# A change to a kernel

A Trainium2 kernel in raw Bass. Each change is traced through the code before it is run; then its result is given, and at the end why.

## The inputs

From the reference program:

~~~python
kernel_name = 'mk_adaln_attn_ffn_d1_seqx_r8_38aae3'
~~~

The reference program's inputs, by name, type and shape:

~~~text
x: float32 [8, 128, 128]
fside_BxS_0: float32 [8, 128]
cond_1024: float32 [8, 128]
L0_attn_Wq: float32 [128, 128]
L0_attn_bq: float32 [128]
L0_attn_Wk: float32 [128, 128]
L0_attn_bk: float32 [128]
L0_attn_Wv: float32 [128, 128]
L0_attn_bv: float32 [128]
L0_attn_Wo: float32 [128, 128]
L0_attn_bo: float32 [128]
L0_cond2_weight: float32 [1, 128, 128, 1]
L0_ffn_ln_w: float32 [128]
L0_ffn_ln_b: float32 [128]
L0_ffn_router_w: float32 [128, 8]
L0_ffn_gate_w: float32 [8, 128, 256]
L0_ffn_up_w: float32 [8, 128, 256]
L0_ffn_down_w: float32 [8, 256, 128]
L0_ffn_sh_gate: float32 [128, 256]
L0_ffn_sh_up: float32 [128, 256]
L0_ffn_sh_down: float32 [256, 128]
~~~

## The kernel

This version passes the check below. Parts that the changes do not touch are left out, as marked.

~~~python
from contextlib import ExitStack
import numpy as np
import concourse.bass as bass
from concourse import mybir
F32 = mybir.dt.float32
BF16 = mybir.dt.bfloat16
F16 = mybir.dt.float16
I32 = mybir.dt.int32
U32 = mybir.dt.uint32
ALU = mybir.AluOpType
ACT = mybir.ActivationFunctionType
AX = mybir.AxisListType
P = 128
B = 8
H = 16
HD = P // H
HG = 4
G = H // HG
PARTS = 3
HB = B // 2
E = 8
FF = 256
FC = FF // P
NT = 512
BLOCKS = B + E - 1
ROW = P + 1
AHEAD = 2
P_SCALE = 2.0 ** 14
RING = 3
STEPS = 31
MU = 0.1
TOL = 1e-9
EPS = 1e-12
LN_EPS = 1e-5
DN_EPS = 1e-8
def adaln_attn_ffn(nc, x, xT, r, c, wqT, wkT, wvT, woT, bias_cols, bo, modT, router, gate_up, down, zero_row, slot_rows,
                   slot_outs, out):
    with ExitStack() as ctx:
        def sb(name, shape, dt=F32):
            return ctx.enter_context(nc.sbuf_tensor(name, shape, dt))
        def sem(name):
            return ctx.enter_context(nc.semaphore(name))
# ... lines 43 to 50 left out
        cols = sb("cols", [P, 5])
        bo_row = sb("bo_row", [P, P])
        modT_sb = sb("modT_sb", [P, P])
        router_sb = sb("router_sb", [P, E])
        gu_sb = sb("gu_sb", [P, E + 1, 2 * FF])
        down_sb = sb("down_sb", [P, E + 1, FC, P])
        ident = sb("ident", [P, P])
# ... lines 58 to 64 left out
        order = sb("order", [P, E])
# ... lines 66 to 68 left out
        before = sb("before", [P, E, E])
# ... lines 70 to 91 left out
        kT_head = sb("kT_head", [P, HG, B, P])
# ... lines 93 to 102 left out
        x2 = sb("x2", [P, B, P])
# ... lines 104 to 107 left out
        h_sb = sb("h_sb", [P, B, P])
        stats = sb("stats", [P, B, 6])
        mv = sb("mv", [P, B, 2])
        rstd = sb("rstd", [P, B])
        rows = sb("rows", [P, B, ROW])
        xfT = sb("xfT", [P, B, P])
        best = sb("best", [P, B])
# ... lines 115 to 127 left out
        slot_index = sb("slot_index", [P, B], U32)
# ... lines 129 to 133 left out
        block_rows = sb("block_rows", [P, BLOCKS, ROW])
        rowsT = sb("rowsT", [P, 2, P])
        silu = sb("silu", [P, 2, FF])
        hmid = sb("hmid", [P, 2, FF])
        hmidT = sb("hmidT", [P, 2, FC * P])
        block_out = sb("block_out", [P, BLOCKS, P])
        routed = sb("routed", [P, B, P])
        y_sb = sb("y_sb", [P, B, P])
        bank = [ctx.enter_context(nc.psum_tensor(f"bank{i}", [P, 512], F32)) for i in range(8)]
        xt_in = sem("xt_in")
# ... lines 144 to 146 left out
        ffn_in = sem("ffn_in")
# ... lines 148 to 160 left out
        dispatch_made = sem("dispatch_made")
# ... lines 162 to 196 left out
        h_mm = sem("h_mm")
        h_ready = sem("h_ready")
        stats_done = sem("stats_done")
        act_tail = sem("act_tail")
        dn_mm = sem("dn_mm")
        ln_mm = sem("ln_mm")
        ln_sb = sem("ln_sb")
        logit_mm = sem("logit_mm")
        score_exp = sem("score_exp")
        hot_ready = sem("hot_ready")
        rank_mm = sem("rank_mm")
        zeroed = sem("zeroed")
        dispatch_step = sem("dispatch_step")
        slot_ready = sem("slot_ready")
        expert_ready = sem("expert_ready")
        score_ready = sem("score_ready")
        scattered = sem("scattered")
        first_rows_in = sem("first_rows_in")
        rows_in = sem("rows_in")
        sh_mm = sem("sh_mm")
        sh_silu_done = sem("sh_silu_done")
        sh_hmid_ready = sem("sh_hmid_ready")
        sh_out_mm = sem("sh_out_mm")
        rest_ready = sem("rest_ready")
        base_ready = sem("base_ready")
# ... lines 222 to 224 left out
        up_mm = sem("up_mm")
        silu_done = sem("silu_done")
        hmid_ready = sem("hmid_ready")
        hmidT_mm = sem("hmidT_mm")
        hmidT_ready = sem("hmidT_ready")
        down_mm = sem("down_mm")
        block_out_ready = sem("block_out_ready")
        outs_stored = sem("outs_stored")
        gathered = [sem(f"gathered_{b}") for b in range(B)]
        y_ready = sem("y_ready")
        out_done = sem("out_done")
        block = ctx.enter_context(nc.Block())
        N_SMALL = 4
        N_W = 6
        TAIL = 16
        def due(t, lag):
            b, rest = divmod(t - lag, G)
            return b if rest == 0 and 0 <= b < B else None
        def evac(act, t):
            act.wait_ge(pt_mm, t + 1)
            if t >= RING:
                act.wait_ge(o_mm, t - RING + 1)
                act.wait_ge(split_done, t - RING + 1)
            nc.scalar.activation(probsT16[:, t % RING, 0], bank[2 + t % 2][:], ACT.Copy, scale=P_SCALE).then_inc(pt_ready, 1)
            nc.scalar.activation(probsT[:, t % RING], bank[2 + t % 2][:], ACT.Copy, scale=P_SCALE).then_inc(pt_ready, 1)
        def upper(ap):
            return ap.bitcast(BF16)[..., 1::2]
        @block.sync
        def _(sp):
            sp.dma_start(x_sb[:], x.rearrange("b n m -> n b m")).then_inc(x_in, 16)
            for t, s in ((r_sb, r), (c_sb, c), (cols, bias_cols), (modT_sb, modT)):
                sp.dma_start(t[:], s).then_inc(small_in, 16)
            for t, s in ((wqT_sb, wqT), (wkT_sb, wkT), (wvT_sb, wvT), (woT_sb, woT), (router_sb, router)):
                sp.dma_start(t[:], s).then_inc(w_in, 16)
            sp.dma_start(bo_row[:], bo.partition_broadcast(P)).then_inc(w_in, 16)
            sp.dma_start(gu_sb[:], gate_up).then_inc(ffn_in, 16)
            sp.dma_start(down_sb[:], down).then_inc(ffn_in, 16)
            sp.dma_start(slot_rows, zero_row.partition_broadcast(BLOCKS * P)).then_inc(zeroed, 16)
            sp.wait_ge(scattered, 16 * B)
            for j in range(BLOCKS):
                sp.dma_start(block_rows[:, j, :], slot_rows[P * j:P * j + P, :]).then_inc(
                    first_rows_in if j < AHEAD else rows_in, 16)
            for j in range(BLOCKS):
                sp.wait_ge(block_out_ready, j + 1)
                sp.dma_start(slot_outs[P * j:P * j + P, :], block_out[:, j, :]).then_inc(outs_stored, 16)
            for b in range(B):
                sp.wait_ge(y_ready, b + 1)
                sp.dma_start(out[b], y_sb[:, b, :]).then_inc(out_done, 16)
            sp.wait_ge(out_done, 16 * B)
        @block.gpsimd
        def _(pool):
            g = nc.gpsimd
            g.memset(ident[:], 0.0).then_inc(pool_step, 1)
            g.memset(head_of[:], 1.0).then_inc(pool_step, 1)
            g.memset(u_prev[:], 1.0).then_inc(pool_step, 1)
            g.memset(ones[:], 1.0).then_inc(const_made, 1)
            g.memset(ones_bf[:], 1.0).then_inc(const_made, 1)
            pool.wait_ge(pool_step, 3)
            g.affine_select(out=ident[:], in_=ident[:], compare_op=ALU.not_equal, fill=1.0, base=0,
                            pattern=[[-1, P]], channel_multiplier=1).then_inc(const_made, 1)
            g.affine_select(out=head_of[:], in_=head_of[:], compare_op=ALU.is_ge, fill=0.0, base=0,
                            pattern=[[-HD, H]], channel_multiplier=1).then_inc(pool_step, 1)
            pool.wait_ge(pool_step, 4)
            g.affine_select(out=head_of[:], in_=head_of[:], compare_op=ALU.is_ge, fill=0.0, base=HD - 1,
# ... lines 289 to 296 left out
            with g.Fori(0, STEPS) as i:
# ... lines 298 to 306 left out
                pool.sem_inc(flags_open, 1)
                g.tensor_scalar(moved[:], u_diff[:], TOL * TOL, None, ALU.is_gt).then_inc(moved_ready, 1)
            g.memset(v9[:, 0], 1.0).then_inc(const2_made, 1)
            g.iota(order[:], pattern=[[-1, E]], base=E, channel_multiplier=0,
                   allow_small_or_imprecise_dtypes=True).then_inc(const2_made, 1)
            pool.wait_ge(w_in, 16 * N_W)
            for b in range(B):
                g.tensor_tensor(x_sb[:, b, :], x_sb[:, b, :], bo_row[:], ALU.add).then_inc(mod_ready, 1)
                g.tensor_scalar(wmodT[:, b, :], modT_sb[:], c_sb[:, b:b + 1], float(P) ** -0.5, ALU.mult,
                                ALU.mult).then_inc(mod_ready, 1)
            g.iota(fills[:], pattern=[[P, B]], base=0, channel_multiplier=0,
                   allow_small_or_imprecise_dtypes=True).then_inc(dispatch_made, 1)
            g.iota(block_no[:], pattern=[[1, BLOCKS]], base=0, channel_multiplier=0,
                   allow_small_or_imprecise_dtypes=True).then_inc(dispatch_made, 1)
            g.memset(tri[:], 1.0).then_inc(pool_step, 1)
            g.memset(upto[:], 1.0).then_inc(pool_step, 1)
            g.memset(before[:], float(P)).then_inc(pool_step, 1)
            pool.wait_ge(pool_step, base + 3 * STEPS + 3)
            g.affine_select(out=tri[:], in_=tri[:], compare_op=ALU.is_ge, fill=0.0, base=-1,
                            pattern=[[1, P]], channel_multiplier=-1).then_inc(dispatch_made, 1)
            g.affine_select(out=upto[:], in_=upto[:], compare_op=ALU.is_ge, fill=0.0, base=0,
                            pattern=[[1, E], [-1, E]], channel_multiplier=0).then_inc(dispatch_made, 1)
            g.affine_select(out=before[:], in_=before[:], compare_op=ALU.is_ge, fill=0.0, base=-1,
                            pattern=[[1, E], [-1, E]], channel_multiplier=0).then_inc(dispatch_made, 1)
            for t in range(B * G):
                pool.wait_ge(pt_ready, 2 * t + 2)
                if t >= RING:
                    pool.wait_ge(o_mm, t - RING + 1)
                g.tensor_tensor(probsT16[:, t % RING, 1], probsT[:, t % RING], probsT16[:, t % RING, 0],
                                ALU.subtract).then_inc(split_done, 1)
            pool.wait_ge(zeroed, 16)
            pool.wait_ge(score_ready, 1)
            pool.wait_ge(slot_ready, 1)
            for b in range(B):
                g.indirect_dma_start(out=slot_rows, out_offset=bass.IndirectOffsetOnAxis(slot_index[:, b:b + 1], 0),
                                     in_=rows[:, b, :], in_offset=None).then_inc(scattered, 16)
            g.tensor_tensor(y_sb[:], x2[:], h_sb[:], ALU.add).then_inc(rest_ready, 1)
            pool.wait_ge(outs_stored, 16 * BLOCKS)
            for b in range(B):
                g.indirect_dma_start(out=routed[:, b, :], out_offset=None, in_=slot_outs,
                                     in_offset=bass.IndirectOffsetOnAxis(slot_index[:, b:b + 1], 0)
                                     ).then_inc(gathered[b], 16)
        @block.scalar
        def _(act):
            act.dma_start(xT_sb[:], xT.rearrange("b m n -> m b n")).then_inc(xt_in, 16)
            for b in range(B):
                act.wait_ge(x_in, 16)
                nc.scalar.activation(kr[:, 0, b, :], x_sb[:, b, :], ACT.Exp, scale=-1.0 / MU,
                                     accum_out=rowsum[:, b:b + 1]).then_inc(exp_done, 1)
            for b in range(B):
                act.wait_ge(xt_in, 16)
                nc.scalar.activation(kcT[:, 0, b, :], xT_sb[:, b, :], ACT.Exp, scale=-1.0 / MU).then_inc(exp_done, 1)
            act.wait_ge(norm_in, 1)
            nc.scalar.activation(dnorm[:], dnorm[:], ACT.Sqrt).then_inc(norm_sqrt, 1)
            act.wait_ge(bias_made, 2)
            for half in range(2):
                act.wait_ge(proj_mm, 2 * half + 1)
# ... lines 364 to 366 left out
            for t in range(B * G + TAIL):
# ... lines 368 to 375 left out
                if b is not None:
                    act.wait_ge(oT_mm, b + 1)
                    if b:
                        act.wait_ge(y_mm, b)
                    nc.scalar.activation(oT_sb[:], bank[5][:, 0:P], ACT.Identity, bias=cols[:, 2:3]).then_inc(oT_ready, 1)
                b = due(t, 13)
                if b is not None:
                    act.wait_ge(h_mm, b + 1)
                    if b == 0:
                        act.wait_ge(bias_made, 3)
                    nc.scalar.activation(h_sb[:, b, :], bank[6][:, 0:P], ACT.Copy,
                                         scale=dnorm[:, b:b + 1]).then_inc(h_ready, 1)
            act.wait_ge(ln_sb, 1)
            nc.scalar.activation(rstd[:], mv[:, :, 1], ACT.Sqrt).then_inc(act_tail, 1)
            act.wait_ge(ln_sb, 2 + 2 * B + 1)
            nc.scalar.activation(score[:], best[:], ACT.Exp, scale=-1.0).then_inc(score_exp, 1)
            for k in range(2 * FC):
                act.wait_ge(sh_mm, 2 * k + 1)
                if k >= 2:
                    act.wait_ge(sh_hmid_ready, k - 1)
                nc.scalar.activation(sh_silu[:, k % 2], bank[2 + k % 2][:], ACT.Silu).then_inc(sh_silu_done, 1)
            for s in range(BLOCKS + 2):
                j = s
                if j < BLOCKS:
                    act.wait_ge(gate_mm, j + 1)
                    if j >= 2:
                        act.wait_ge(hmid_ready, j - 1)
                    nc.scalar.activation(silu[:, j % 2], bank[2 + j % 2][:, 0:FF], ACT.Silu,
                                         scale=block_rows[:, j, P:P + 1]).then_inc(silu_done, 1)
                j = s - 2
                if j >= 0:
                    act.wait_ge(down_mm, j + 1)
                    nc.scalar.activation(block_out[:, j, :], bank[7][:, 0:P], ACT.Copy).then_inc(block_out_ready, 1)
                j = s - 1
                if 0 <= j < BLOCKS:
                    act.wait_ge(hmidT_mm, j + 1)
                    if j >= 2:
                        act.wait_ge(down_mm, j - 1)
                    nc.scalar.activation(hmidT[:, j % 2], bank[6][:, 0:FC * P], ACT.Copy).then_inc(hmidT_ready, 1)
        @block.tensor
        def _(pe):
            mm = nc.tensor.matmul
            pe.wait_ge(const_made, 3)
            pe.wait_ge(exp_done, B)
            mm(bank[0][:, 0:B], ones[:], rowsum[:], start=True, stop=True).then_inc(total_mm, 1)
            pe.wait_ge(mod_ready, 2)
            mm(bank[5][:, 0:B], mod_sq[:], c_sq[:], start=True, stop=True).then_inc(dn_mm, 1)
            pe.wait_ge(kernels_made, 2)
            def products(i, out, matrix, side, ready, done):
                for k in reversed(range(PARTS)):
                    pe.wait_ge(ready, i * PARTS + (PARTS - k))
                    for b in range(B):
                        last = mm(out[:, PARTS * b:PARTS * b + PARTS - k], upper(matrix[:, k, b, :]),
                                  upper(inv[:, side, 0:PARTS - k, b:b + 1]).rearrange("p k b -> p (k b)"),
                                  start=(k == PARTS - 1 and b == 0), stop=(k == 0), skip_group_check=True)
                last.then_inc(done, 1)
# ... lines 432 to 454 left out
            def scores(t):
                b, q = divmod(t, G)
                if t >= 2:
                    pe.wait_ge(shift_done, t - 1)
                mm(bank[t % 2][:], qT_group[:, q, b, :], kT_head[:, :, b, :], start=True, stop=True).then_inc(s_mm, 1)
            def transposes(t):
                pe.wait_ge(prob_done, t + 1)
                if t >= 2:
                    pe.wait_ge(pt_ready, 2 * (t - 1))
                for hh in range(HG):
                    last = nc.tensor.transpose(bank[2 + t % 2][:, P * hh:P * hh + P], probs[:, t % 2, hh, :], ident[:])
                last.then_inc(pt_mm, 1)
# ... lines 467 to 483 left out
            for t in range(B * G + TAIL):
# ... lines 485 to 491 left out
                if b is not None:
                    pe.wait_ge(o_ready, b + 1)
                    if b:
                        pe.wait_ge(x2_ready, b)
                    nc.tensor.transpose(bank[5][:, 0:P], o_sb[:], ident[:]).then_inc(oT_mm, 1)
                b = due(t, 10)
                if b is not None:
                    pe.wait_ge(oT_ready, b + 1)
                    mm(bank[5][:, 0:P], oT_sb[:], woT_sb[:], start=True, stop=True).then_inc(y_mm, 1)
                b = due(t, 12)
                if b is not None:
# ... lines 503 to 505 left out
                    if b:
                        pe.wait_ge(h_ready, b)
                    mm(bank[6][:, 0:P], wmodT[:, b, :], x2[:, b, :], start=True, stop=True).then_inc(h_mm, 1)
            for b in range(B):
                pe.wait_ge(ln_sb, 2 + b + 1)
                if b >= 2:
                    pe.wait_ge(ln_sb, 2 + B + b - 1)
                nc.tensor.transpose(bank[b % 2][:, 0:P], rows[:, b, 0:P], ident[:]).then_inc(ln_mm, 1)
            for b in range(B):
                pe.wait_ge(ln_sb, 2 + B + b + 1)
                last = mm(bank[7][:, E * b:E * b + E], xfT[:, b, :], router_sb[:], start=True, stop=True)
            last.then_inc(logit_mm, 1)
            pe.wait_ge(ffn_in, 32)
            def shared(k):
                half, ch = divmod(k, FC)
                src = xfT[:, HB * half:HB * half + HB, :]
                if k >= 2:
                    pe.wait_ge(sh_silu_done, k - 1)
                    pe.wait_ge(sh_hmid_ready, k - 1)
                mm(bank[2 + k % 2][:], gu_sb[:, E, P * ch:P * ch + P], src, start=True, stop=True).then_inc(sh_mm, 1)
                mm(bank[4 + k % 2][:], gu_sb[:, E, FF + P * ch:FF + P * ch + P], src,
                   start=True, stop=True).then_inc(sh_mm, 1)
            shared(0)
            pe.wait_ge(hot_ready, 1)
            pe.wait_ge(dispatch_made, 5)
            hot = one_hot[:].rearrange("p b e -> p (b e)")
            mm(bank[0][:, 0:B * E], tri[:], hot, start=True, stop=False, skip_group_check=True)
            for k in range(1, B):
                mm(bank[0][:, E * k:B * E], ones_bf[:], hot[:, 0:E * (B - k)], start=False, stop=(k == B - 1),
                   skip_group_check=True)
            for b in range(B):
                last = mm(bank[1][:, 0:E], ones_bf[:], one_hot[:, b, :], start=(b == 0), stop=(b == B - 1))
            last.then_inc(rank_mm, 1)
            for k in range(1, 2 * FC):
                shared(k)
            for half in range(2):
                pe.wait_ge(sh_hmid_ready, FC * (half + 1))
                for b in range(HB):
                    for ch in range(FC):
                        last = mm(bank[6 + half][:, P * b:P * b + P], sh_hmid[:, half, ch, P * b:P * b + P],
                                  down_sb[:, E, ch, :], start=(ch == 0), stop=(ch == FC - 1))
                last.then_inc(sh_out_mm, 1)
            pe.wait_ge(expert_ready, 1)
            _, expert_of = nc.values_load_multi_w_load_instructions(
                expert_index[0:1, :], engines=[mybir.EngineType.PE], min_val=0, max_val=E - 1,
                skip_runtime_bounds_check_because="the kernel takes the minimum with E - 1 of a count")
            pe.wait_ge(slot_ready, 1)
            pe.wait_ge(first_rows_in, 16 * AHEAD)
            for s in range(BLOCKS + 3):
                j = s
                if j < BLOCKS:
                    if j == AHEAD:
                        pe.wait_ge(rows_in, 16 * (BLOCKS - AHEAD))
                    if j >= 2:
                        pe.wait_ge(rowsT_ready, j - 1)
                    nc.tensor.transpose(bank[j % 2][:, 0:P], block_rows[:, j, 0:P], ident[:]).then_inc(rowsT_mm, 1)
                j = s - 1
                if 0 <= j < BLOCKS:
                    pe.wait_ge(rowsT_ready, j + 1)
                    if j >= 2:
                        pe.wait_ge(silu_done, j - 1)
                    elif j == 0:
                        pe.wait_ge(sh_silu_done, 2 * FC)
                    mm(bank[2 + j % 2][:, 0:FF], rowsT[:, j % 2], gu_sb[:, bass.ds(expert_of[j], 1), 0:FF],
                       start=True, stop=True).then_inc(gate_mm, 1)
                    if j >= 2:
                        pe.wait_ge(hmid_ready, j - 1)
# ... lines 573 to 594 left out
        def _(dve):
            v = nc.vector
            count = [0]
            def done(ins):
                count[0] += 1
                ins.then_inc(dve_step, 1)
                dve.wait_ge(dve_step, count[0])
# ... lines 602 to 687 left out
            dve.wait_ge(v_ready, 2)
            v.tensor_tensor(v9[:, 1], v9[:, 0], upper(v9[:, 0]), ALU.subtract).then_inc(v_parts, 1)
            dve.wait_ge(v_parts, 1)
            v.tensor_tensor(v9[:, 2], v9[:, 1], upper(v9[:, 1]), ALU.subtract).then_inc(v_parts, 1)
            def row_max(t):
                dve.wait_ge(s_mm, t + 1)
                v.tensor_reduce(neg_max[:, t % 2], bank[t % 2][:].rearrange("p (h k) -> p h k", h=HG), AX.X, ALU.max,
                                negate=True).then_inc(max_done, 1)
            def shift(t):
                dve.wait_ge(max_done, t + 1)
                if t >= 2:
                    dve.wait_ge(prob_done, t - 1)
                v.tensor_tensor(shifted[:, t % 2], bank[t % 2][:].rearrange("p (h k) -> p h k", h=HG),
                                neg_max[:, t % 2].unsqueeze(2).broadcast_to([P, HG, P]), ALU.add).then_inc(shift_done, 1)
            for t in range(B * G + TAIL):
                if t < B * G:
                    row_max(t)
                b = due(t, 7)
                if b is not None:
                    dve.wait_ge(o_mm, G * (b + 1))
                    v.tensor_reduce(o9[:], bank[4 + 3 * (b % 2)][:, 0:PARTS * H * (HD + 1)]
                                    .rearrange("p (h k d) -> p h d k", h=H, k=PARTS), AX.X, ALU.add).then_inc(o9_ready, 1)
                b = due(t, 8)
                if b is not None:
                    dve.wait_ge(o9_ready, b + 1)
                    v.reciprocal(inv_den[:], o9[:, :, HD]).then_inc(den_ready, 1)
                b = due(t, 15)
                if b is not None:
# ... lines 716 to 718 left out
                if b is not None:
                    dve.wait_ge(y_mm, b + 1)
                    if b == 0:
                        dve.wait_ge(mod_ready, 2 + 2 * B)
                    v.tensor_tensor(x2[:, b, :], bank[5][:, 0:P], x_sb[:, b, :], ALU.add).then_inc(x2_ready, 1)
                if t < B * G:
                    shift(t)
                b = due(t, 8)
                if b is not None:
                    dve.wait_ge(den_ready, b + 1)
                    if b:
                        dve.wait_ge(oT_mm, b)
                    v.tensor_tensor(o_sb[:].rearrange("p (h d) -> p h d", h=H), o9[:, :, 0:HD],
                                    inv_den[:].unsqueeze(2).broadcast_to([P, H, HD]), ALU.mult).then_inc(o_ready, 1)
            dve.wait_ge(stats_done, B)
            for b in range(B):
                last = v.bn_aggr(mv[:, b, :], stats[:, b, :])
            done(last)
            v.tensor_scalar(mv[:, :, 1], mv[:, :, 1], LN_EPS, None, ALU.add).then_inc(ln_sb, 1)
            dve.wait_ge(act_tail, 1)
            v.reciprocal(rstd[:], rstd[:]).then_inc(ln_sb, 1)
            dve.wait_ge(ln_sb, 2)
            for b in range(B):
                v.tensor_scalar(rows[:, b, 0:P], h_sb[:, b, :], mv[:, b, 0:1], rstd[:, b:b + 1], ALU.subtract,
                                ALU.mult).then_inc(ln_sb, 1)
            for b in range(B):
                dve.wait_ge(ln_mm, b + 1)
                v.tensor_scalar(xfT[:, b, :], bank[b % 2][:, 0:P], cols[:, 3:4], cols[:, 4:5], ALU.mult,
                                ALU.add).then_inc(ln_sb, 1)
            logits = bank[7][:, 0:B * E].rearrange("p (b e) -> p b e", b=B)
            dve.wait_ge(logit_mm, 1)
            v.tensor_reduce(best[:], logits, AX.X, ALU.max).then_inc(ln_sb, 1)
            dve.wait_ge(ln_sb, 2 + 2 * B + 1)
            done(v.tensor_tensor(hit[:], logits, best[:].unsqueeze(2).broadcast_to([P, B, E]), ALU.is_equal))
            done(v.tensor_tensor(hit2[:], hit[:], order[:].unsqueeze(1).broadcast_to([P, B, E]), ALU.mult))
            done(v.tensor_reduce(first[:], hit2[:], AX.X, ALU.max))
# ... lines 755 to 757 left out
            done(v.tensor_scalar(score[:], score[:], 1.0, None, ALU.add))
            v.reciprocal(rows[:, :, P], score[:]).then_inc(score_ready, 1)
            dve.wait_ge(rank_mm, 1)
            done(v.tensor_tensor(used[:], bank[1][:, 0:E].unsqueeze(2).broadcast_to([P, E, B]),
# ... lines 762 to 777 left out
            done(v.tensor_reduce(block_expert[:], passed[:], AX.X, ALU.add))
            v.tensor_scalar(expert_index[:], block_expert[:], float(E - 1), None, ALU.min).then_inc(expert_ready, 1)
            for k in range(2 * FC):
                dve.wait_ge(sh_silu_done, k + 1)
                dve.wait_ge(sh_mm, 2 * k + 2)
                v.tensor_tensor(sh_hmid[:, k // FC, k % FC], bank[4 + k % 2][:], sh_silu[:, k % 2],
                                ALU.mult).then_inc(sh_hmid_ready, 1)
            def to_features(j):
                dve.wait_ge(rowsT_mm, j + 1)
                if j >= 2:
                    dve.wait_ge(up_mm, j - 1)
                v.tensor_scalar(rowsT[:, j % 2], bank[j % 2][:, 0:P], cols[:, 3:4], cols[:, 4:5], ALU.mult,
                                ALU.add).then_inc(rowsT_ready, 1)
            dve.wait_ge(rest_ready, 1)
            for half in range(2):
                dve.wait_ge(sh_out_mm, half + 1)
                v.tensor_tensor(y_sb[:, HB * half:HB * half + HB, :], bank[6 + half][:].rearrange("p (b t) -> p b t", b=HB),
                                y_sb[:, HB * half:HB * half + HB, :], ALU.add).then_inc(base_ready, 1)
            to_features(0)
            for j in range(BLOCKS):
                if j + 1 < BLOCKS:
                    to_features(j + 1)
                dve.wait_ge(silu_done, j + 1)
                dve.wait_ge(up_mm, j + 1)
                if j >= 2:
                    dve.wait_ge(hmidT_mm, j - 1)
                v.scalar_tensor_tensor(hmid[:, j % 2], bank[4 + j % 2][:, 0:FF], block_rows[:, j, P:P + 1],
                                       silu[:, j % 2], ALU.mult, ALU.mult).then_inc(hmid_ready, 1)
            dve.wait_ge(base_ready, 2)
            for b in range(B):
                dve.wait_ge(gathered[b], 16)
                v.tensor_tensor(y_sb[:, b, :], routed[:, b, :], y_sb[:, b, :], ALU.add).then_inc(y_ready, 1)
def kernel(**inputs):
    import concourse.bacc as bacc
    from concourse.bass_utils import run_bass_kernel_spmd
    a = {k: np.asarray(t) for k, t in inputs.items()}
    gate_up = np.concatenate([np.concatenate([a["L0_ffn_gate_w"], a["L0_ffn_up_w"]], axis=2),
                              np.concatenate([a["L0_ffn_sh_gate"], a["L0_ffn_sh_up"]], axis=1)[None]])
    down = np.concatenate([a["L0_ffn_down_w"], a["L0_ffn_sh_down"][None]])
    laid = {
        "x": a["x"],
        "xT": a["x"].transpose(0, 2, 1),
        "r": a["fside_BxS_0"].T,
        "c": a["cond_1024"].T,
        "wqT": a["L0_attn_Wq"].T,
        "wkT": a["L0_attn_Wk"].T,
        "wvT": a["L0_attn_Wv"].T,
        "woT": a["L0_attn_Wo"].T,
        "bias_cols": np.stack([a["L0_attn_bq"], a["L0_attn_bk"], a["L0_attn_bv"], a["L0_ffn_ln_w"],
                               a["L0_ffn_ln_b"]], axis=1),
        "bo": a["L0_attn_bo"],
        "modT": a["L0_cond2_weight"][0, :, :, 0].T,
        "router": a["L0_ffn_router_w"],
        "gate_up": gate_up.transpose(1, 0, 2),
        "down": down.reshape(E + 1, FC, P, P).transpose(2, 0, 1, 3),
        "zero_row": np.zeros(ROW, np.float32),
    }
    laid = {f"{k}_dram": np.ascontiguousarray(t) for k, t in laid.items()}
    nc = bacc.Bacc("TRN2", target_bir_lowering=False, num_devices=1)
    args = [nc.dram_tensor(k, t.shape, mybir.dt.from_np(t.dtype), kind="ExternalInput").ap() for k, t in laid.items()]
    args.append(nc.dram_tensor("slot_rows_dram", (BLOCKS * P, ROW), F32, kind="Internal").ap())
    args.append(nc.dram_tensor("slot_outs_dram", (BLOCKS * P, P), F32, kind="Internal").ap())
    args.append(nc.dram_tensor("out_dram", (B, P, P), F32, kind="ExternalOutput").ap())
    adaln_attn_ffn(nc, *args)
    got = run_bass_kernel_spmd(nc, [laid], core_ids=[0])
    return got.results[0]["out_dram"]
~~~

## The check

Each version is built for the chip and then run in the instruction-level simulator with its race detector on. The run must end, and the outputs must be finite and agree with the reference within bounds. A version can fail by a data race, a semaphore race, a deadlock, NaN or inf, wrong values, a read of memory that it has not written, or a refusal by the build. The simulator fills memory that was never written with NaN and refuses most reads of bytes that still belong to an earlier tile.

## Change 1, to the kernel above

~~~diff
--- before.py
+++ after.py
@@ -23,8 +23,8 @@
 FC = FF // P
 NT = 512
 BLOCKS = B + E - 1
-ROW = P + 1
-AHEAD = 2
+ROW = P + 2
+FETCH = 3
 P_SCALE = 2.0 ** 14
 RING = 3
 STEPS = 31
@@ -33,8 +33,8 @@
 EPS = 1e-12
 LN_EPS = 1e-5
 DN_EPS = 1e-8
-def adaln_attn_ffn(nc, x, xT, r, c, wqT, wkT, wvT, woT, bias_cols, bo, modT, router, gate_up, down, zero_row, slot_rows,
-                   slot_outs, out):
+def adaln_attn_ffn(nc, x, xT, r, c, wqT, wkT, wvT, woT, bias_cols, bo, modT, router, gate_up, down, empty_rows, zero_row,
+                   slot_rows, slot_base, out):
     with ExitStack() as ctx:
         def sb(name, shape, dt=F32):
             return ctx.enter_context(nc.sbuf_tensor(name, shape, dt))
@@ -136,8 +136,10 @@
         silu = sb("silu", [P, 2, FF])
         hmid = sb("hmid", [P, 2, FF])
         hmidT = sb("hmidT", [P, 2, FC * P])
-        block_out = sb("block_out", [P, BLOCKS, P])
-        routed = sb("routed", [P, B, P])
+        of_blocks = kT_head[:].rearrange("p h b t -> p (h b) t")
+        block_base = of_blocks[:, 0:BLOCKS]
+        block_out = of_blocks[:, BLOCKS:2 * BLOCKS]
+        token_index = sb("token_index", [P, BLOCKS], U32)
         y_sb = sb("y_sb", [P, B, P])
         bank = [ctx.enter_context(nc.psum_tensor(f"bank{i}", [P, 512], F32)) for i in range(8)]
         xt_in = sem("xt_in")
@@ -197,10 +199,14 @@
         h_mm = sem("h_mm")
         h_ready = sem("h_ready")
         stats_done = sem("stats_done")
-        act_tail = sem("act_tail")
+        var_ready = sem("var_ready")
+        root_done = sem("root_done")
+        rstd_ready = sem("rstd_ready")
+        normed = sem("normed")
+        xfT_ready = sem("xfT_ready")
+        best_ready = sem("best_ready")
         dn_mm = sem("dn_mm")
         ln_mm = sem("ln_mm")
-        ln_sb = sem("ln_sb")
         logit_mm = sem("logit_mm")
         score_exp = sem("score_exp")
         hot_ready = sem("hot_ready")
@@ -211,8 +217,10 @@
         expert_ready = sem("expert_ready")
         score_ready = sem("score_ready")
         scattered = sem("scattered")
-        first_rows_in = sem("first_rows_in")
-        rows_in = sem("rows_in")
+        rows_in = [sem(f"rows_in_{g}") for g in range(BLOCKS // FETCH)]
+        base_scattered = sem("base_scattered")
+        base_in = sem("base_in")
+        token_ready = sem("token_ready")
         sh_mm = sem("sh_mm")
         sh_silu_done = sem("sh_silu_done")
         sh_hmid_ready = sem("sh_hmid_ready")
@@ -229,17 +237,18 @@
         hmidT_ready = sem("hmidT_ready")
         down_mm = sem("down_mm")
         block_out_ready = sem("block_out_ready")
-        outs_stored = sem("outs_stored")
-        gathered = [sem(f"gathered_{b}") for b in range(B)]
-        y_ready = sem("y_ready")
         out_done = sem("out_done")
         block = ctx.enter_context(nc.Block())
         N_SMALL = 4
         N_W = 6
-        TAIL = 16
+        TAIL = 12
         def due(t, lag):
             b, rest = divmod(t - lag, G)
             return b if rest == 0 and 0 <= b < B else None
+        def root(act, half):
+            bs = slice(HB * half, HB * half + HB)
+            act.wait_ge(var_ready, half + 1)
+            nc.scalar.activation(rstd[:, bs], mv[:, bs, 1], ACT.Sqrt).then_inc(root_done, 1)
         def evac(act, t):
             act.wait_ge(pt_mm, t + 1)
             if t >= RING:
@@ -259,18 +268,20 @@
             sp.dma_start(bo_row[:], bo.partition_broadcast(P)).then_inc(w_in, 16)
             sp.dma_start(gu_sb[:], gate_up).then_inc(ffn_in, 16)
             sp.dma_start(down_sb[:], down).then_inc(ffn_in, 16)
-            sp.dma_start(slot_rows, zero_row.partition_broadcast(BLOCKS * P)).then_inc(zeroed, 16)
+            for j in range(BLOCKS):
+                sp.dma_start(slot_rows[P * j:P * j + P, :], empty_rows).then_inc(zeroed, 16)
+            sp.dma_start(slot_base, zero_row.partition_broadcast(BLOCKS * P)).then_inc(zeroed, 16)
             sp.wait_ge(scattered, 16 * B)
-            for j in range(BLOCKS):
-                sp.dma_start(block_rows[:, j, :], slot_rows[P * j:P * j + P, :]).then_inc(
-                    first_rows_in if j < AHEAD else rows_in, 16)
-            for j in range(BLOCKS):
-                sp.wait_ge(block_out_ready, j + 1)
-                sp.dma_start(slot_outs[P * j:P * j + P, :], block_out[:, j, :]).then_inc(outs_stored, 16)
-            for b in range(B):
-                sp.wait_ge(y_ready, b + 1)
-                sp.dma_start(out[b], y_sb[:, b, :]).then_inc(out_done, 16)
-            sp.wait_ge(out_done, 16 * B)
+            for g in range(BLOCKS // FETCH):
+                sp.dma_start(block_rows[:, FETCH * g:FETCH * g + FETCH, :],
+                             slot_rows[P * FETCH * g:P * FETCH * (g + 1), :].rearrange("(j p) f -> p j f", p=P)
+                             ).then_inc(rows_in[g], 16)
+            sp.wait_ge(base_scattered, 16 * B)
+            for g in range(BLOCKS // FETCH):
+                sp.dma_start(block_base[:, FETCH * g:FETCH * g + FETCH, :],
+                             slot_base[P * FETCH * g:P * FETCH * (g + 1), :].rearrange("(j p) f -> p j f", p=P)
+                             ).then_inc(base_in, 16)
+            sp.wait_ge(out_done, 16 * BLOCKS)
         @block.gpsimd
         def _(pool):
             g = nc.gpsimd
@@ -318,6 +329,8 @@
                    allow_small_or_imprecise_dtypes=True).then_inc(dispatch_made, 1)
             g.iota(block_no[:], pattern=[[1, BLOCKS]], base=0, channel_multiplier=0,
                    allow_small_or_imprecise_dtypes=True).then_inc(dispatch_made, 1)
+            g.iota(rows[:, :, P + 1], pattern=[[P, B]], base=0, channel_multiplier=1,
+                   allow_small_or_imprecise_dtypes=True).then_inc(dispatch_made, 1)
             g.memset(tri[:], 1.0).then_inc(pool_step, 1)
             g.memset(upto[:], 1.0).then_inc(pool_step, 1)
             g.memset(before[:], float(P)).then_inc(pool_step, 1)
@@ -334,18 +347,24 @@
                     pool.wait_ge(o_mm, t - RING + 1)
                 g.tensor_tensor(probsT16[:, t % RING, 1], probsT[:, t % RING], probsT16[:, t % RING, 0],
                                 ALU.subtract).then_inc(split_done, 1)
-            pool.wait_ge(zeroed, 16)
+            pool.wait_ge(h_ready, B)
+            g.tensor_tensor(y_sb[:], x2[:], h_sb[:], ALU.add).then_inc(rest_ready, 1)
+            pool.wait_ge(zeroed, 16 * (BLOCKS + 1))
             pool.wait_ge(score_ready, 1)
+            pool.wait_ge(dispatch_made, 6)
             pool.wait_ge(slot_ready, 1)
             for b in range(B):
                 g.indirect_dma_start(out=slot_rows, out_offset=bass.IndirectOffsetOnAxis(slot_index[:, b:b + 1], 0),
                                      in_=rows[:, b, :], in_offset=None).then_inc(scattered, 16)
-            g.tensor_tensor(y_sb[:], x2[:], h_sb[:], ALU.add).then_inc(rest_ready, 1)
-            pool.wait_ge(outs_stored, 16 * BLOCKS)
             for b in range(B):
-                g.indirect_dma_start(out=routed[:, b, :], out_offset=None, in_=slot_outs,
-                                     in_offset=bass.IndirectOffsetOnAxis(slot_index[:, b:b + 1], 0)
-                                     ).then_inc(gathered[b], 16)
+                pool.wait_ge(base_ready, b // HB + 1)
+                g.indirect_dma_start(out=slot_base, out_offset=bass.IndirectOffsetOnAxis(slot_index[:, b:b + 1], 0),
+                                     in_=y_sb[:, b, :], in_offset=None).then_inc(base_scattered, 16)
+            pool.wait_ge(token_ready, 1)
+            for j in range(BLOCKS):
+                pool.wait_ge(block_out_ready, j + 1)
+                g.indirect_dma_start(out=out, out_offset=bass.IndirectOffsetOnAxis(token_index[:, j:j + 1], 0),
+                                     in_=block_out[:, j, :], in_offset=None).then_inc(out_done, 16)
         @block.scalar
         def _(act):
             act.dma_start(xT_sb[:], xT.rearrange("b m n -> m b n")).then_inc(xt_in, 16)
@@ -385,16 +404,17 @@
                         act.wait_ge(bias_made, 3)
                     nc.scalar.activation(h_sb[:, b, :], bank[6][:, 0:P], ACT.Copy,
                                          scale=dnorm[:, b:b + 1]).then_inc(h_ready, 1)
-            act.wait_ge(ln_sb, 1)
-            nc.scalar.activation(rstd[:], mv[:, :, 1], ACT.Sqrt).then_inc(act_tail, 1)
-            act.wait_ge(ln_sb, 2 + 2 * B + 1)
+                if t == B * G + 6:
+                    root(act, 0)
+            root(act, 1)
+            act.wait_ge(best_ready, 1)
             nc.scalar.activation(score[:], best[:], ACT.Exp, scale=-1.0).then_inc(score_exp, 1)
             for k in range(2 * FC):
                 act.wait_ge(sh_mm, 2 * k + 1)
                 if k >= 2:
                     act.wait_ge(sh_hmid_ready, k - 1)
                 nc.scalar.activation(sh_silu[:, k % 2], bank[2 + k % 2][:], ACT.Silu).then_inc(sh_silu_done, 1)
-            for s in range(BLOCKS + 2):
+            for s in range(BLOCKS + 1):
                 j = s
                 if j < BLOCKS:
                     act.wait_ge(gate_mm, j + 1)
@@ -402,10 +422,6 @@
                         act.wait_ge(hmid_ready, j - 1)
                     nc.scalar.activation(silu[:, j % 2], bank[2 + j % 2][:, 0:FF], ACT.Silu,
                                          scale=block_rows[:, j, P:P + 1]).then_inc(silu_done, 1)
-                j = s - 2
-                if j >= 0:
-                    act.wait_ge(down_mm, j + 1)
-                    nc.scalar.activation(block_out[:, j, :], bank[7][:, 0:P], ACT.Copy).then_inc(block_out_ready, 1)
                 j = s - 1
                 if 0 <= j < BLOCKS:
                     act.wait_ge(hmidT_mm, j + 1)
@@ -506,16 +522,6 @@
                     if b:
                         pe.wait_ge(h_ready, b)
                     mm(bank[6][:, 0:P], wmodT[:, b, :], x2[:, b, :], start=True, stop=True).then_inc(h_mm, 1)
-            for b in range(B):
-                pe.wait_ge(ln_sb, 2 + b + 1)
-                if b >= 2:
-                    pe.wait_ge(ln_sb, 2 + B + b - 1)
-                nc.tensor.transpose(bank[b % 2][:, 0:P], rows[:, b, 0:P], ident[:]).then_inc(ln_mm, 1)
-            for b in range(B):
-                pe.wait_ge(ln_sb, 2 + B + b + 1)
-                last = mm(bank[7][:, E * b:E * b + E], xfT[:, b, :], router_sb[:], start=True, stop=True)
-            last.then_inc(logit_mm, 1)
-            pe.wait_ge(ffn_in, 32)
             def shared(k):
                 half, ch = divmod(k, FC)
                 src = xfT[:, HB * half:HB * half + HB, :]
@@ -525,9 +531,25 @@
                 mm(bank[2 + k % 2][:], gu_sb[:, E, P * ch:P * ch + P], src, start=True, stop=True).then_inc(sh_mm, 1)
                 mm(bank[4 + k % 2][:], gu_sb[:, E, FF + P * ch:FF + P * ch + P], src,
                    start=True, stop=True).then_inc(sh_mm, 1)
+            def norm_transposes(half):
+                for b in range(HB):
+                    pe.wait_ge(normed, HB * half + b + 1)
+                    last = nc.tensor.transpose(bank[half][:, P * b:P * b + P], rows[:, HB * half + b, 0:P], ident[:])
+                last.then_inc(ln_mm, 1)
+            def logits(half):
+                pe.wait_ge(xfT_ready, half + 1)
+                for b in range(HB * half, HB * half + HB):
+                    last = mm(bank[7][:, E * b:E * b + E], xfT[:, b, :], router_sb[:], start=True, stop=True)
+                last.then_inc(logit_mm, 1)
+            pe.wait_ge(ffn_in, 32)
+            norm_transposes(0)
+            logits(0)
             shared(0)
+            norm_transposes(1)
+            logits(1)
+            shared(1)
             pe.wait_ge(hot_ready, 1)
-            pe.wait_ge(dispatch_made, 5)
+            pe.wait_ge(dispatch_made, 6)
             hot = one_hot[:].rearrange("p b e -> p (b e)")
             mm(bank[0][:, 0:B * E], tri[:], hot, start=True, stop=False, skip_group_check=True)
             for k in range(1, B):
@@ -536,7 +558,7 @@
             for b in range(B):
                 last = mm(bank[1][:, 0:E], ones_bf[:], one_hot[:, b, :], start=(b == 0), stop=(b == B - 1))
             last.then_inc(rank_mm, 1)
-            for k in range(1, 2 * FC):
+            for k in range(2, 2 * FC):
                 shared(k)
             for half in range(2):
                 pe.wait_ge(sh_hmid_ready, FC * (half + 1))
@@ -550,12 +572,11 @@
                 expert_index[0:1, :], engines=[mybir.EngineType.PE], min_val=0, max_val=E - 1,
                 skip_runtime_bounds_check_because="the kernel takes the minimum with E - 1 of a count")
             pe.wait_ge(slot_ready, 1)
-            pe.wait_ge(first_rows_in, 16 * AHEAD)
             for s in range(BLOCKS + 3):
                 j = s
                 if j < BLOCKS:
-                    if j == AHEAD:
-                        pe.wait_ge(rows_in, 16 * (BLOCKS - AHEAD))
+                    if j % FETCH == 0:
+                        pe.wait_ge(rows_in[j // FETCH], 16)
                     if j >= 2:
                         pe.wait_ge(rowsT_ready, j - 1)
                     nc.tensor.transpose(bank[j % 2][:, 0:P], block_rows[:, j, 0:P], ident[:]).then_inc(rowsT_mm, 1)
@@ -699,6 +720,25 @@
                     dve.wait_ge(prob_done, t - 1)
                 v.tensor_tensor(shifted[:, t % 2], bank[t % 2][:].rearrange("p (h k) -> p h k", h=HG),
                                 neg_max[:, t % 2].unsqueeze(2).broadcast_to([P, HG, P]), ALU.add).then_inc(shift_done, 1)
+            def variances(half):
+                bs = slice(HB * half, HB * half + HB)
+                dve.wait_ge(stats_done, HB * half + HB)
+                for b in range(HB * half, HB * half + HB):
+                    last = v.bn_aggr(mv[:, b, :], stats[:, b, :])
+                done(last)
+                v.tensor_scalar(mv[:, bs, 1], mv[:, bs, 1], LN_EPS, None, ALU.add).then_inc(var_ready, 1)
+            def normalize(half):
+                bs = slice(HB * half, HB * half + HB)
+                dve.wait_ge(root_done, half + 1)
+                v.reciprocal(rstd[:, bs], rstd[:, bs]).then_inc(rstd_ready, 1)
+                dve.wait_ge(rstd_ready, half + 1)
+                for b in range(HB * half, HB * half + HB):
+                    v.tensor_scalar(rows[:, b, 0:P], h_sb[:, b, :], mv[:, b, 0:1], rstd[:, b:b + 1], ALU.subtract,
+                                    ALU.mult).then_inc(normed, 1)
+            def features(half):
+                dve.wait_ge(ln_mm, half + 1)
+                v.tensor_scalar(xfT[:, HB * half:HB * half + HB, :], bank[half][:].rearrange("p (b t) -> p b t", b=HB),
+                                cols[:, 3:4], cols[:, 4:5], ALU.mult, ALU.add).then_inc(xfT_ready, 1)
             for t in range(B * G + TAIL):
                 if t < B * G:
                     row_max(t)
@@ -730,25 +770,18 @@
                         dve.wait_ge(oT_mm, b)
                     v.tensor_tensor(o_sb[:].rearrange("p (h d) -> p h d", h=H), o9[:, :, 0:HD],
                                     inv_den[:].unsqueeze(2).broadcast_to([P, H, HD]), ALU.mult).then_inc(o_ready, 1)
-            dve.wait_ge(stats_done, B)
-            for b in range(B):
-                last = v.bn_aggr(mv[:, b, :], stats[:, b, :])
-            done(last)
-            v.tensor_scalar(mv[:, :, 1], mv[:, :, 1], LN_EPS, None, ALU.add).then_inc(ln_sb, 1)
-            dve.wait_ge(act_tail, 1)
-            v.reciprocal(rstd[:], rstd[:]).then_inc(ln_sb, 1)
-            dve.wait_ge(ln_sb, 2)
-            for b in range(B):
-                v.tensor_scalar(rows[:, b, 0:P], h_sb[:, b, :], mv[:, b, 0:1], rstd[:, b:b + 1], ALU.subtract,
-                                ALU.mult).then_inc(ln_sb, 1)
-            for b in range(B):
-                dve.wait_ge(ln_mm, b + 1)
-                v.tensor_scalar(xfT[:, b, :], bank[b % 2][:, 0:P], cols[:, 3:4], cols[:, 4:5], ALU.mult,
-                                ALU.add).then_inc(ln_sb, 1)
+                if t == B * G + 6:
+                    variances(0)
+                if t == B * G + 9:
+                    normalize(0)
+            variances(1)
+            features(0)
+            normalize(1)
+            features(1)
             logits = bank[7][:, 0:B * E].rearrange("p (b e) -> p b e", b=B)
-            dve.wait_ge(logit_mm, 1)
-            v.tensor_reduce(best[:], logits, AX.X, ALU.max).then_inc(ln_sb, 1)
-            dve.wait_ge(ln_sb, 2 + 2 * B + 1)
+            dve.wait_ge(logit_mm, 2)
+            v.tensor_reduce(best[:], logits, AX.X, ALU.max).then_inc(best_ready, 1)
+            dve.wait_ge(best_ready, 1)
             done(v.tensor_tensor(hit[:], logits, best[:].unsqueeze(2).broadcast_to([P, B, E]), ALU.is_equal))
             done(v.tensor_tensor(hit2[:], hit[:], order[:].unsqueeze(1).broadcast_to([P, B, E]), ALU.mult))
             done(v.tensor_reduce(first[:], hit2[:], AX.X, ALU.max))
@@ -788,25 +821,36 @@
                     dve.wait_ge(up_mm, j - 1)
                 v.tensor_scalar(rowsT[:, j % 2], bank[j % 2][:, 0:P], cols[:, 3:4], cols[:, 4:5], ALU.mult,
                                 ALU.add).then_inc(rowsT_ready, 1)
+            def hidden(j):
+                dve.wait_ge(silu_done, j + 1)
+                dve.wait_ge(up_mm, j + 1)
+                if j >= 2:
+                    dve.wait_ge(hmidT_mm, j - 1)
+                v.scalar_tensor_tensor(hmid[:, j % 2], bank[4 + j % 2][:, 0:FF], block_rows[:, j, P:P + 1],
+                                       silu[:, j % 2], ALU.mult, ALU.mult).then_inc(hmid_ready, 1)
+            def output(j):
+                dve.wait_ge(down_mm, j + 1)
+                if j == 0:
+                    dve.wait_ge(base_in, 16 * (BLOCKS // FETCH))
+                v.tensor_tensor(block_out[:, j, :], bank[7][:, 0:P], block_base[:, j, :],
+                                ALU.add).then_inc(block_out_ready, 1)
             dve.wait_ge(rest_ready, 1)
             for half in range(2):
                 dve.wait_ge(sh_out_mm, half + 1)
                 v.tensor_tensor(y_sb[:, HB * half:HB * half + HB, :], bank[6 + half][:].rearrange("p (b t) -> p b t", b=HB),
                                 y_sb[:, HB * half:HB * half + HB, :], ALU.add).then_inc(base_ready, 1)
             to_features(0)
-            for j in range(BLOCKS):
+            for j in range(BLOCKS + 2):
                 if j + 1 < BLOCKS:
                     to_features(j + 1)
-                dve.wait_ge(silu_done, j + 1)
-                dve.wait_ge(up_mm, j + 1)
+                if j < BLOCKS:
+                    hidden(j)
+                if j == FETCH:
+                    for g in range(BLOCKS // FETCH):
+                        dve.wait_ge(rows_in[g], 16)
+                    v.tensor_copy(token_index[:], block_rows[:, :, P + 1]).then_inc(token_ready, 1)
                 if j >= 2:
-                    dve.wait_ge(hmidT_mm, j - 1)
-                v.scalar_tensor_tensor(hmid[:, j % 2], bank[4 + j % 2][:, 0:FF], block_rows[:, j, P:P + 1],
-                                       silu[:, j % 2], ALU.mult, ALU.mult).then_inc(hmid_ready, 1)
-            dve.wait_ge(base_ready, 2)
-            for b in range(B):
-                dve.wait_ge(gathered[b], 16)
-                v.tensor_tensor(y_sb[:, b, :], routed[:, b, :], y_sb[:, b, :], ALU.add).then_inc(y_ready, 1)
+                    output(j - 2)
 def kernel(**inputs):
     import concourse.bacc as bacc
     from concourse.bass_utils import run_bass_kernel_spmd
@@ -830,14 +874,15 @@
         "router": a["L0_ffn_router_w"],
         "gate_up": gate_up.transpose(1, 0, 2),
         "down": down.reshape(E + 1, FC, P, P).transpose(2, 0, 1, 3),
-        "zero_row": np.zeros(ROW, np.float32),
+        "empty_rows": np.concatenate([np.zeros((P, P + 1)), B * P + np.arange(P)[:, None]], axis=1, dtype=np.float32),
+        "zero_row": np.zeros(P, np.float32),
     }
     laid = {f"{k}_dram": np.ascontiguousarray(t) for k, t in laid.items()}
     nc = bacc.Bacc("TRN2", target_bir_lowering=False, num_devices=1)
     args = [nc.dram_tensor(k, t.shape, mybir.dt.from_np(t.dtype), kind="ExternalInput").ap() for k, t in laid.items()]
     args.append(nc.dram_tensor("slot_rows_dram", (BLOCKS * P, ROW), F32, kind="Internal").ap())
-    args.append(nc.dram_tensor("slot_outs_dram", (BLOCKS * P, P), F32, kind="Internal").ap())
-    args.append(nc.dram_tensor("out_dram", (B, P, P), F32, kind="ExternalOutput").ap())
+    args.append(nc.dram_tensor("slot_base_dram", (BLOCKS * P, P), F32, kind="Internal").ap())
+    args.append(nc.dram_tensor("out_dram", (B * P + P, P), F32, kind="ExternalOutput").ap())
     adaln_attn_ffn(nc, *args)
     got = run_bass_kernel_spmd(nc, [laid], core_ids=[0])
-    return got.results[0]["out_dram"]
+    return got.results[0]["out_dram"][0:B * P].reshape(B, P, P)
~~~

### Trace

1. The diff, hunk by hunk.
- Constants: `ROW` = 130, `AHEAD` goes, `FETCH = 3`; `BLOCKS` = 15, five fetch groups.
- Signature: `empty_rows` and `slot_base` come, `slot_outs` goes.
- Buffers: `block_base` and `block_out` become views of `kT_head` (32 rows of 128 floats, rows 0-14 and 15-29); `token_index` is new; `routed` goes.
- Semaphores: `ln_sb` and `act_tail` split into six; `rows_in[0..4]`, `base_scattered`, `base_in`, `token_ready` come; `outs_stored`, `gathered`, `y_ready` go.
- `TAIL` 16 to 12; `root(act, half)` is new.
- Sync: 16 fills on `zeroed`, grouped loads of `block_rows` and `block_base`, no stores.
- Pool: an `iota` into `rows[:, :, P + 1]`; the `y_sb` sum moves up behind `h_ready`; scatters into `slot_base` and `out`.
- Act: `root` at t = 38 and after the loop; the `block_out` copy out of `bank[7]` goes.
- PE: transposes and logits by halves (`bank[half]`, `bank[7]`); `shared(1)` moves up; `dispatch_made` 6; waits on `rows_in[j // FETCH]`.
- DVE: `variances`, `normalize`, `features`, `hidden`, `output`, the `token_index` copy.
- Host: new arrays, `out_dram` of 1152 rows, cut to 1024.

2. Does the shortened loop still reach every lagged step? B = 8, G = 16 // 4 = 4, so B·G = 32. The loop `for t in range(B * G + TAIL)` ran t = 0..47 and now runs t = 0..43. `due(t, lag)` returns b at t = lag + 4b, so batch 7 needs t = lag + 28.
- lag 7: 35; lag 8: 36; lag 10: 38; lag 12: 40; lag 13: 41; lag 15: 43.
All are at most 43. The largest printed lag, `due(t, 15)`, lands on the last trip. The old 16 carried four spare trips, so it does not contradict this. Three `due` lines (Act before `oT_mm`, PE before `o_ready`, DVE before `y_mm`) are left out; the printed consumers at lags 10 and 12 follow them.

3. Can the in-loop half steps wait in a cycle? DVE at t = 38 runs `variances(0)`: `dve.wait_ge(stats_done, HB * half + HB)` = 4. The body under `due(t, 15)` is left out; at that lag batch 3 falls at t = 27, well before 38. Act at t = 38 waits `var_ready` ≥ 1, which DVE raises at the end of its own t = 38. DVE up to there needs `y_mm`, `oT_mm`, `o_mm`; `y_mm` 8 (PE, t = 38) needs `oT_ready` 8, which Act issues in its loop body ahead of the `root` line. DVE t = 41 waits `root_done` ≥ 1, from Act t = 38. PE t = 40 waits `h_ready` ≥ 7, from Act t = 37. After the loops: `variances(1)` needs `stats_done` 8 (t = 43); `features(0)` needs `ln_mm` 1, which needs `normed` 1..4 (DVE t = 41) and `ffn_in` 32. `root(act, 1)` needs `var_ready` 2, issued before `features(0)`. No cycle forms.

4. Halves of `mv` and `rstd`. `done(last)` fences `bn_aggr` before the epsilon add. Act reads `mv[:, bs, 1]` after `var_ready`; DVE's reciprocal follows `root_done`, and `dve.wait_ge(rstd_ready, half + 1)` fences the pointer scalar. Half 1 touches columns 4-7 only. `h_sb[:, b]` is read behind `stats_done`. Each new semaphore here is incremented by compute instructions of one engine, so counts are unambiguous.

5. PSUM banks in the new PE order.
- `norm_transposes(0)` writes `bank[0]` after `normed` 1, which DVE issues at t = 41, after the last `shift(30)` and `shift(31)` reads of banks 0 and 1. Four 128-column outputs fill 512 columns.
- `logits(0)` writes `bank[7]` columns 0-31 after `xfT_ready` 1; the `o9` reduce of `bank[4 + 3 * 1]` was at t = 35. `logits(1)` starts with `start=True`; by the Trainium skill, PSUM page, that clears written-bits and not data, so columns 0-31 survive. DVE reads only after `logit_mm` 2.
- `shared(0)` (banks 2, 4) and `shared(1)` (banks 3, 5) read `xfT[:, 0:4]`, ready at `xfT_ready` 1. The last read of `bank[5]` is the `x2` add, earlier in DVE's stream than `features(0)`; the last `evac` of `bank[3]` precedes `o_mm` 32.
- The rank matmuls overwrite banks 0 and 1 after `xfT_ready` 2, so both `features` reads are done.
`sh_mm` counts keep the order k = 0, 1, 2, 3.

6. `dispatch_made`. Pool's printed increments go from five to six, and both waits use 6, the full count. The `iota` gives 128·b + p, the row of `out` for token p of batch b, matching the final reshape. The scatter reads all 130 columns: 0-127 and 128 behind `score_ready`, 129 behind `dispatch_made` 6.

7. The `y_sb` sum. `pool.wait_ge(h_ready, B)` covers `h_sb`; `h_mm` for batch 7 read `x2[:, 7]`, so `x2` is written too. DVE adds the shared expert after `rest_ready`; Pool's `base_ready` waits are 1 for b = 0..3 and 2 for b = 4..7, matching the halves.

8. DMA counts. `zeroed`: 15 + 1 DMAs = 256 = `16 * (BLOCKS + 1)`. `scattered` and `base_scattered`: 128, full counts. `rows_in[g]` has one DMA each. `base_in`: five DMAs, wait 80, the full count. The `(j p) f -> p j f` rearrange sits on the DRAM side, shapes [128, 3, 130] and [128, 3, 128]. Unfilled slots carry zeros and token 1024 + p.

9. The `kT_head` alias. Its last printed reader is `scores(31)`. The `block_base` load follows `base_scattered`, behind `base_ready`, `sh_out_mm`, a PE increment far later than `scores(31)`. `block_out` rows 15-29 do not overlap rows 0-14.

10. `bank[7]` now drained by DVE. `output(j)` increments `block_out_ready` once per block, as Act did. The PE down matmul and its waits are left out (lines 573-594). From the printed lags, `output(j)` sits at DVE trip j + 2, after `hidden(j + 2)`, which needs `up_mm` j + 3. `to_features(j + 1)` at trip j feeds PE's gate at s = j + 2. With `hmidT_mm` and `down_mm` filling PE's `BLOCKS + 3` range at lags 2 and 3, `down(j + 1)` at s = j + 4 needs `output(j)`, which needs `up(j + 2)` from s = j + 3 and `down(j)` from s = j + 3. DVE trip j + 2 also needs transpose j + 3, from s = j + 3. All are earlier. At trip 2, `base_in` 80 depends only on `base_ready` and `scattered`.

11. The final scatter into `out`. `token_index` is copied at trip 3 after all five `rows_in`; Pool waits `token_ready`, then `block_out_ready` j + 1. Within one DMA, indices are unique: distinct tokens, or 1024 + p by partition. Across DMAs they are not. 1920 slots hold 1024 tokens, so 896 are empty, and with 128 dump rows many blocks name the same row 1024 + p. Pool issues scatter j + 1 after `block_out_ready` j + 2 only, with no wait on `out_done`. The Trainium skill, DMA page, states that DMAs on one queue are not ordered and only the completion semaphore orders them. So scatters 0 and 1 both name the whole of `out` as destination, and empty slots in the same partition of two blocks write the same DRAM row with nothing between them. By counting, 896 writes onto 128 rows make such repeats certain for any routing. The rows are cut on the host, but the writes remain unordered. The earlier scatters into `slot_rows` and `slot_base` use distinct slots per token and have no such overlap.

12. Weighing. Steps 2-10 close on printed lines, apart from the unseen PE wait on `bank[7]`. Step 11 leaves a write-after-write on rows 1024-1151 of `out`, present on every schedule, though harmless to the returned values. The forecast is that the race detector reports it during the `out` scatters; a pass is possible only if those overlapping dump-row writes go unreported.

Verdict before the run: it fails with a data race (chance of passing: 36 in 100).

### Result

The version failed with a data race.

~~~text
RaceCondition: Single-core race (core 0)
WRITE(out_dram) without proper synchronization with prior op WRITE(out_dram) that updates out_done to 16, but this WRITE only waited on out_done >= 0. Both are SDMA packets (numbered per (queue, engine) ring, over the whole run, in the order their producers registered them): prior is packet #16 on SWDGE queue 0 (qPoolDynamic) engine 8; current is packet #17 on SWDGE queue 0 (qPoolDynamic) engine 8: same ring (engine 8), but no packet from #16 up to (not including) #17 carries DMB or WB, and a bit on the later packet itself orders nothing before it. Remedy: DMB or WB on the earlier packet (or o [cut]
Prior Instruction I-330 :  PL DMACopy out=[dt.float32@out_dram_set:[[128, 1152], [1, 128]]] in=[dt.float32@kT_head_set+1920:[[4096, 128], [1, 128]], dt.uint32@token_index_set:[[15, 128], [1, 1]], R[Pool_last_index_328]] queue=qPoolDynamic mode=Copy oob_is_err=True cce_op=AluOpType.bypass single_packet=False ant_dge_precooked=False  update:S[out_done]+=16
Current Instruction I-334 :  PL DMACopy out=[dt.float32@out_dram_set:[[128, 1152], [1, 128]]] in=[dt.float32@kT_head_set+2048:[[4096, 128], [1, 128]], dt.uint32@token_index_set+1:[[15, 128], [1, 1]], R[Pool_last_index_332]] queue=qPoolDynamic mode=Copy oob_is_err=True cce_op=AluOpType.bypass single_packet=False ant_dge_precooked=False  update:S[out_done]+=16
~~~

## Trying a fix

Step 11 found it: I-330 and I-334 are scatters 0 and 1 into `out`, their packets #16 and #17 share engine 8, and I-334 waited on `out_done` >= 0, not 16. Scatter j needs 16 * j; a wait there leaves the dump-row layout alone. The message's remedy is cut.

~~~diff
--- before.py
+++ after.py
@@ -364,4 +364,6 @@
             for j in range(BLOCKS):
                 pool.wait_ge(block_out_ready, j + 1)
+                if j:
+                    pool.wait_ge(out_done, 16 * j)
                 g.indirect_dma_start(out=out, out_offset=bass.IndirectOffsetOnAxis(token_index[:, j:j + 1], 0),
                                      in_=block_out[:, j, :], in_offset=None).then_inc(out_done, 16)
~~~

Before scatter j exactly j DMAs have been issued on `out_done`, so 16 * j is the full count and every earlier write to rows 1024 to 1151 has landed. Only Pool issues these DMAs and nothing else waits on Pool there, so no cycle arises; the final 240 stays. The remaining risk is a fault in blocks after the first two, perhaps around `bank[7]` and the left-out down matmul waits, which the first error hid. It weighs little. Chance of passing: 87 in 100.

The patched version passed the check.

The run confirms that a full `out_done` count before each scatter clears the report, and no second fault showed; it was not run on a chip. The patch cures the fault. It gives up the overlap between scatters into `out`. Filler rows of their own for each block, in `empty_rows` and a longer `out_dram`, are another place to mend. The forecast's "nothing else waits on Pool there" is false: SP waits for `out_done` 240, harmlessly.

## Why change 1 failed

The rule comes from the Trainium skill, DMA: Bandwidth & Descriptors: one queue or engine does not order two DMAs' writes, and only the completion semaphore does. Before the change, disjoint destinations protected these lines: each block had its own slice of `slot_outs`, and each batch its own `out[b]`.

On a chip (not run) the writes of the failing version would be unordered too, but the shared rows are ones that `[0:B * P]` discards, so the code shows no harm to the result.

The trace in hindsight. Step 11 decided it. One claim is false: step 12 says that steps 2-10 close on printed lines apart from the PE wait on `bank[7]`, but several of them also rest on other left-out lines. Step 11's remark that both scatters "name the whole of `out`" is not what makes the race: the scatters into `slot_rows` each name the whole of their destination too, and passed without waits between them before the change. The repeated rows make it. The result settles step 12's doubt: writes to discarded rows are reported.

Steps 2, 3, 4, 5 and 10 rested on left-out lines or guessed lags (`stats_done`, `oT_ready`, `o_mm`, the down matmul's waits), as did step 11's distinct `slot_index` values. The patched version leaves those lines alone and passed, so the simulator found no fault there.

To carry over. When padded slots are scattered by several indirect DMAs with no completion wait between them, check that the filler indices differ across the DMAs, not only within one, even if those rows are later thrown away.
